# Macaron block: half-weighted MoE feed-forward, linear attention, second half-weighted MoE feed-forward

A Trainium2 kernel in raw Bass, and a series of changes to it. Each change is traced through the code, then its result is given.

The kernel runs 16 steps of 512 tokens, two steps to a pair and 18 units to a step: two shared and sixteen routed experts. For each unit the tensor engine forms gate and up products in `gateP` and `upP` from high and low halves of the operands, the scalar engine applies Silu, and the vector engine multiplies. Routed units pass through an `SU` slot and are scaled by `CB` on the vector engine or Pool into an `A` slot. The scalar engine and Pool split that slot, and four units later the tensor engine accumulates the down product into `yP`. Attention for one batch element is spread over fixed `u` positions of each of pairs 2 to 5, and counting semaphores order the engines throughout.

## The inputs

The reference program's inputs, by name, type and shape:

~~~text
L0_attn_x: float32 [4, 1024, 128]
L0_attn_Wqkv_w: float32 [384, 128]
L0_attn_Wqkv_b: float32 [384]
L0_attn_gn_w: float32 [128]
L0_attn_gn_b: float32 [128]
L0_attn_out_w: float32 [128, 128]
L0_attn_out_b: float32 [128]
L0_ffn_router_w: float32 [16, 128]
L0_ffn_bias: float32 [16]
L0_ffn_gate_w: float32 [16, 128, 128]
L0_ffn_up_w: float32 [16, 128, 128]
L0_ffn_down_w: float32 [16, 128, 128]
L0_ffn_sh_gate_w: float32 [128, 256]
L0_ffn_sh_up_w: float32 [128, 256]
L0_ffn_sh_down_w: float32 [256, 128]
~~~

## The kernel

This version passes the check below. Parts that the changes do not touch are left out, as marked.

~~~python
from contextlib import ExitStack
import concourse.bass as bass
from concourse import mybir
F32 = mybir.dt.float32
F32R = mybir.dt.float32r
U32 = mybir.dt.uint32
ALU = mybir.AluOpType
ACT = mybir.ActivationFunctionType
AX = mybir.AxisListType
P = 128
HEAD = 4
EPS = 1e-5
GROUPS, PER_GROUP = 4, 4
TOP_GROUPS, TOP_K = 2, 4
ROUTED_SCALE = 2.5
SHARED = 2
BLOCK = 512
TILES = BLOCK // P
NEAR_ZERO = 2.0 ** -24
def macaron_kernel(nc, x, Wqkv_w, Wqkv_b, gn_w, gn_b, out_w, out_b, router_w, bias,
                   gate_w, up_w, down_w, sh_gate_w, sh_up_w, sh_down_w, out):
    BATCH, SEQ, D = x.shape
    E = router_w.shape[0]
    UNITS = SHARED + E
    PAIR = 2 * UNITS
    BT = SEQ // P
    NBLK = BATCH * SEQ // BLOCK
    STEPS = 2 * NBLK
    PAIRS = STEPS // 2
    LAST = PAIRS - 1
    ATT0, ATT1 = 2, BATCH + 2
    LAG = 4
    SUS = 3
    SLOTS = 4
    POOL_WEIGHTED = (10, 13, 16)
    ESEM = 4
    CSEM = 2
    AHEAD = 10
    ROUTE_OPS = 27
    IDENT_AT = 4
    CONSTS = 12
    ATT_OPS = 20
    assert D == P and BT * P == SEQ and NBLK == 2 * BATCH and E == GROUPS * PER_GROUP
    x_v = x.rearrange("b (p j) d -> b p j d", j=BT)
    out_v = out.rearrange("b (p h j) d -> b h p j d", h=2, j=TILES)
    ctx = ExitStack()
    with ctx:
        def sb(name, shape, dt=F32):
            return ctx.enter_context(nc.sbuf_tensor(name, shape, dt))
        def pb(name):
            return ctx.enter_context(nc.psum_tensor(name, [P, 512], F32))
        def sem(name):
            return ctx.enter_context(nc.semaphore(name))
        X = sb("X", [P, BATCH * BT, P])
        W_in = sb("W_in", [P, UNITS, 3, P])
        W_hi = sb("W_hi", [P, UNITS, 3, P], F32R)
        W_lo = sb("W_lo", [P, UNITS, 3, P], F32R)
        XT = sb("XT", [P, BLOCK])
        XT_hi = sb("XT_hi", [P, 2, BLOCK], F32R)
        XT_lo = sb("XT_lo", [P, 2, BLOCK], F32R)
        S = sb("S", [P, 2, BLOCK])
        SU = sb("SU", [P, SUS, BLOCK])
        A = sb("A", [P, SLOTS, BLOCK])
        A_hi = sb("A_hi", [P, SLOTS, BLOCK], F32R)
        A_lo = sb("A_lo", [P, SLOTS, BLOCK], F32R)
        CB = sb("CB", [P, E, BLOCK])
        YT = sb("YT", [P, BLOCK])
# ... lines 68 to 73 left out
        XN = sb("XN", [P, TILES, P])
# ... lines 75 to 100 left out
        CT = sb("CT", [E * TILES, P])
# ... lines 102 to 110 left out
        RT = sb("RT", [P, E])
# ... lines 112 to 130 left out
        XA = sb("XA", [P, BT, P + 1])
        XAT = sb("XAT", [P, BT, P])
        GS = sb("GS", [P, P + 1])
# ... lines 134 to 141 left out
        AT = sb("AT", [P, P + 1])
# ... lines 143 to 165 left out
        combT = nc.dram_tensor("combT", [STEPS, E, BLOCK], F32, kind="Internal").ap()
# ... lines 167 to 193 left out
        VE = E - len(POOL_WEIGHTED)
        POOLED = len(POOL_WEIGHTED)
        def weighted_by(step, w):
            if w in POOL_WEIGHTED:
                return pool_weighted, POOLED * step + POOL_WEIGHTED.index(w) + 1
            return weighted, VE * step + sum(v not in POOL_WEIGHTED for v in range(SHARED, w + 1))
        @block.sync
        def _(sp):
# ... lines 202 to 205 left out
            for i, w in enumerate((sh_gate_w, sh_up_w)):
                sp.dma_start(W_in[:, 0:SHARED, i, :],
                             w.rearrange("d (s f) -> d s f", s=SHARED)).then_inc(w_in[0], 16)
            sp.dma_start(W_in[:, 0:SHARED, 2, :],
                         sh_down_w.rearrange("(s f) d -> f s d", s=SHARED)).then_inc(w_in[0], 16)
            for g in range(E // ESEM):
                for i, w in enumerate((gate_w, up_w, down_w)):
# ... lines 213 to 219 left out
            for dst, src in ((Wq[:, 0:P], Wqkv_w[0:P]),
# ... lines 221 to 228 left out
                             (bob[:, :], out_b.unsqueeze(0).broadcast_to([P, P]))):
                sp.dma_start(dst, src).then_inc(small_in, 16)
            def spread_weights(t, first):
                sp.wait_ge(ct_ready, t + 1)
                sp.dma_start(combT[bass.ds(t, 1)].rearrange("o e (j p) -> (o e j) p", p=P),
                             CT[:, :]).then_inc(ct_stored, 16)
                sp.wait_ge(ct_stored, 16 * (t + 1))
                for g in range(E // CSEM):
                    if not first:
                        sp.wait_ge(high_done, UNITS * (t - 1) + SHARED + (g + 1) * CSEM)
                    src = combT[bass.ds(t, 1), g * CSEM:(g + 1) * CSEM, :]
                    sp.dma_start(CB[:, g * CSEM:(g + 1) * CSEM, :],
                                 src.broadcast_to([P, CSEM, BLOCK])).then_inc(cb_in[g], 16)
            def store(t):
                sp.wait_ge(x_updated, t + 1)
                blk = t - NBLK
                dst = out_v[bass.ds(blk // 2, 1), bass.ds(blk % 2, 1)]
                sp.dma_start(dst.rearrange("b h p j d -> (b h p) j d"),
                             X[:, bass.ds(blk * TILES, TILES), :]).then_inc(stored, 16)
# ... lines 248 to 256 left out
        def _(pool):
            def split_low(unit):
                pool.wait_ge(w_hi_done, unit + 1)
                pool.tensor_tensor(W_lo[:, unit, :, :], W_in[:, unit, :, :],
                                   W_hi[:, unit, :, :].bitcast(F32),
                                   ALU.subtract).then_inc(w_lo_done, 1)
            def split_activations(n, slot):
                pool.wait_ge(high_done, n + 1)
                pool.tensor_tensor(A_lo[:, slot, :], A[:, slot, :], A_hi[:, slot, :].bitcast(F32),
                                   ALU.subtract).then_inc(low_done, 1)
            def step_rstd(t):
                pool.wait_ge(stats_seq, 4 * (t + 1))
                pool.tensor_tensor(rstd[:, :], vareps[:, :], half[:, 0:TILES],
                                   ALU.pow).then_inc(rstd_ready, 1)
                pool.wait_ge(rstd_ready, 2 * t + 1)
                pool.tensor_tensor(shift[:, :], nmean[:, :], rstd[:, :], ALU.mult).then_inc(rstd_ready, 1)
            def next_low(t, q):
                pool.wait_ge(xt_hi_ready, t + 1)
                pool.tensor_tensor(XT_lo[:, q, :], XT[:, :], XT_hi[:, q, :].bitcast(F32),
                                   ALU.subtract).then_inc(xt_lo_ready, 1)
            pool.memset(ident[:, :], 0.0).then_inc(const_seq, 1)
            pool.memset(half[:, :], -0.5).then_inc(const_seq, 1)
            pool.memset(ones[:, :], 1.0).then_inc(const_seq, 1)
            pool.wait_ge(const_seq, 3)
            pool.affine_select(out=ident[:, :], in_=ident[:, :], compare_op=ALU.not_equal, fill=1.0,
                               base=0, pattern=[[-1, P]], channel_multiplier=1).then_inc(const_seq, 1)
            step_rstd(0)
# ... lines 284 to 287 left out
            pool.iota(enum[:, :, :, :], pattern=[[0, TILES], [1, E], [0, TOP_K]], base=0,
                      channel_multiplier=0, allow_small_or_imprecise_dtypes=True).then_inc(const_seq, 1)
            pool.wait_ge(const_seq, 9)
            pool.affine_select(out=before[:, :, :, :], in_=before[:, :, :, :], compare_op=ALU.is_ge,
                               fill=0.0, base=-1, pattern=[[0, TILES], [1, GROUPS], [-1, GROUPS]],
                               channel_multiplier=0).then_inc(const_seq, 1)
            heads = blk1[:, :].rearrange("p (h c) -> p h c", c=HEAD)
            pool.affine_select(out=heads, in_=heads, compare_op=ALU.is_ge, fill=0.0, base=0,
                               pattern=[[-HEAD, P // HEAD], [0, HEAD]],
                               channel_multiplier=1).then_inc(const_seq, 1)
            pool.wait_ge(const_seq, 11)
            pool.affine_select(out=heads, in_=heads, compare_op=ALU.is_ge, fill=0.0, base=HEAD - 1,
                               pattern=[[HEAD, P // HEAD], [0, HEAD]],
                               channel_multiplier=-1).then_inc(const_seq, 1)
            def pair(p, first, attention, last):
                n = PAIR * p
                for u in range(PAIR):
                    w, s = u % UNITS, u // UNITS
                    if w in POOL_WEIGHTED:
                        pool.wait_ge(mul_done, n + u + 1)
                        pool.wait_ge(low_done, n + u + 1 - SLOTS)
                        pool.wait_ge(cb_in[(w - SHARED) // CSEM], 16 * (2 * p + s + 1))
                        pool.tensor_tensor(A[:, u % SLOTS, :], SU[:, u % SUS, :], CB[:, w - SHARED, :],
                                           ALU.mult).then_inc(pool_weighted, 1)
                    if w == 1 and not (last and s == 1):
                        step_rstd(2 * p + s + 1)
                    if w == 7 and not (last and s == 1):
                        next_low(2 * p + s + 1, (s + 1) % 2)
                    if attention and u == 5:
                        pool.wait_ge(att_seq, ATT_OPS * (p - ATT0) + 4)
                        pool.tensor_tensor(arstd[:, :], avar[:, :], half[:, :],
                                           ALU.pow).then_inc(att_pow, 1)
                        pool.wait_ge(att_pow, 3 * (p - ATT0) + 1)
                        pool.tensor_tensor(ashift[:, :], anmean[:, :], arstd[:, :],
                                           ALU.mult).then_inc(att_pow, 1)
                    if attention and u == 30:
                        pool.wait_ge(att_seq, ATT_OPS * (p - ATT0) + 15)
                        pool.tensor_tensor(grstd[:, :], gvar[:, :], half[:, 0:1],
                                           ALU.pow).then_inc(att_pow, 1)
                    if not (first and u == 0):
                        split_activations(n + u - 1, (u - 1) % SLOTS)
            for unit in range(AHEAD):
                split_low(unit)
            pair(0, True, False, False)
            for p in range(1, ATT0):
                pair(p, False, False, False)
            with pool.Fori(ATT0, ATT1) as p:
                pair(p, False, True, False)
            for p in range(ATT1, LAST):
                pair(p, False, False, False)
            pair(LAST, False, False, True)
            split_activations(PAIR * PAIRS - 1, (PAIR - 1) % SLOTS)
        @block.tensor
        def _(pe):
            def product(dst, hi_w, lo_w, hi_x, lo_x, start, stop):
                pe.matmul(dst, hi_w, hi_x, start=start, stop=False)
                pe.matmul(dst, lo_w, hi_x, start=False, stop=False)
                return pe.matmul(dst, hi_w, lo_x, start=False, stop=stop)
            def down(n, u, t):
                w = u % UNITS
                if w == 0 and not (isinstance(t, int) and t == 0):
                    pe.wait_ge(y_copied, t)
                pe.wait_ge(low_done, n + u + 1)
                product(yP[:, :], W_hi[:, w, 2, :], W_lo[:, w, 2, :], A_hi[:, u % SLOTS, :],
                        A_lo[:, u % SLOTS, :], w == 0, w == UNITS - 1).then_inc(down_done, 1)
            def transpose_back(t):
                pe.wait_ge(y_copied, t + 1)
                for j in range(TILES):
                    mm = pe.transpose(backP[:, j * P:(j + 1) * P], YT[:, j * P:(j + 1) * P], ident[:, :])
                mm.then_inc(y_back, 1)
            def transpose_next(t):
                pe.wait_ge(xn_ready, 2 * (t + 1))
                for j in range(TILES):
                    mm = pe.transpose(prepP[:, j * P:(j + 1) * P], XN[:, j, :], ident[:, :])
                mm.then_inc(xt_done, 1)
            def logits(t):
                pe.wait_ge(xt_ready, t + 1)
                for j in range(TILES):
                    mm = pe.matmul(prepP[:, j * E:(j + 1) * E], XT[:, j * P:(j + 1) * P], RT[:, :],
                                   start=True, stop=True)
                mm.then_inc(logits_done, 1)
            def transpose_weights(t):
                pe.wait_ge(route_seq, ROUTE_OPS * (t + 1))
                pe.transpose(prepP[:, 0:P], comb[:, :], ident[:, :]).then_inc(ct_done, 1)
            def attention_stage(u, b):
                v = ATT_OPS * b
                if u == 12:
                    pe.wait_ge(xa_ready, b + 1)
                    for j in range(BT):
                        mm = pe.matmul(attP[:, 0:P + 1], XA[:, j, 0:P], XA[:, j, :],
                                       start=(j == 0), stop=(j == BT - 1))
                    mm.then_inc(att_pe, 1)
                if u in (12, 15):
                    g = (u - 12) // 3
                    if g == 0:
                        pe.wait_ge(x_updated, 2 * (b + ATT0))
                    else:
                        pe.wait_ge(att_act, 6 * b + 2)
                    for j in range(TILES):
                        mm = pe.transpose(backP[:, j * P:(j + 1) * P], XA[:, g * TILES + j, 0:P], ident[:, :])
                    mm.then_inc(att_pe, 1)
                if u == 16:
                    pe.wait_ge(att_act, 6 * b + 1)
                    pe.wait_ge(att_seq, v + 5)
                    pe.matmul(attP[:, 0:P], GS[:, 0:P], WvT[:, :], start=True, stop=True)
                    pe.matmul(attP[:, P:2 * P], s_row[:, :], WvT[:, :], start=True, stop=True)
                    pe.matmul(attP[:, 2 * P:3 * P], s_row[:, :], ident[:, :],
                              start=True, stop=True).then_inc(att_pe, 1)
                if u == 19:
                    pe.wait_ge(att_seq, v + 8)
                    pe.matmul(attP[:, 0:P], WkT[:, :], P1[:, :], start=True, stop=True).then_inc(att_pe, 1)
                if u == 21:
                    pe.wait_ge(att_seq, v + 10)
                    pe.matmul(attP[:, 0:P + 1], Mm[:, :], Wq[:, :], start=True, stop=True)
                    pe.matmul(attP[:, 2 * P:3 * P], Wq[:, 0:P], Mm[:, :],
                              start=True, stop=True).then_inc(att_pe, 1)
                if u == 23:
                    pe.wait_ge(att_act, 6 * b + 5)
                    pe.matmul(attP[:, 0:P + 1], Am[:, :], Gc[:, :], start=True, stop=True).then_inc(att_pe, 1)
                if u == 26:
                    pe.wait_ge(att_seq, v + 12)
                    pe.matmul(attP[:, 2 * P:2 * P + 1], blkm[:, :], chmean[:, :],
                              start=True, stop=True).then_inc(att_pe, 1)
                if u == 29:
                    pe.wait_ge(att_seq, v + 14)
                    pe.matmul(attP[:, 3 * P:3 * P + 1], blkm[:, :], dev2[:, :],
                              start=True, stop=True).then_inc(att_pe, 1)
                if u == 32:
                    pe.wait_ge(att_seq, v + 19)
                    pe.matmul(attP[:, 0:P], ATs[:, :], WoT[:, :], start=True, stop=True)
                    pe.matmul(attP[:, P:2 * P], zb[:, :], WoT[:, :], start=True, stop=True).then_inc(att_pe, 1)
                if u == 34:
                    pe.wait_ge(att_act, 6 * b + 6)
                    pe.wait_ge(att_seq, v + 20)
                    pe.wait_ge(x_updated, 2 * (b + ATT0) + 1)
                    for g, bank in enumerate((attP, backP)):
                        for j in range(TILES):
                            mm = pe.matmul(bank[:, j * P:(j + 1) * P], XAT[:, g * TILES + j, :], Bm[:, :],
                                           start=True, stop=True)
                        mm.then_inc(att_pe, 1)
            def pair(p, first, attention, last, after=False):
                n, t0 = PAIR * p, 2 * p
                for u in range(PAIR + (LAG if last else 0)):
                    w, s = u % UNITS, u // UNITS
                    if u < PAIR:
                        if first and u < UNITS:
                            if u < AHEAD:
                                pe.wait_ge(w_lo_done, u + 1)
                            else:
                                pe.wait_ge(w_lo_late, u + 1 - AHEAD)
                        if w == 0:
                            pe.wait_ge(xt_lo_ready, t0 + s + 1)
                        for i, (dst, done, left) in enumerate(((gateP[u % 2], gate_done, silu_done),
                                                               (upP[u % 2], up_done, mul_done))):
                            if not (first and u < 2):
                                pe.wait_ge(left, n + u - 1)
                            product(dst[:, :], W_hi[:, w, i, :], W_lo[:, w, i, :], XT_hi[:, s, :],
                                    XT_lo[:, s, :], True, True).then_inc(done, 1)
                    if not (first and u < LAG):
                        down(n, u - LAG, t0 + (u - LAG) // UNITS)
                    if w == 6 and not (first and s == 0):
                        if attention and s == 1:
                            pe.wait_ge(att_act, 6 * (p - ATT0) + 3)
                        if s == 0 and after:
                            pe.wait_ge(attended, 2 * (p - ATT0 + 1))
                        transpose_back(t0 + s - 1)
                    if first and u == 1:
                        transpose_weights(0)
                    if first and u == 6:
                        pe.wait_ge(small_in, 16 * 10)
                        for i, matrix in enumerate((Wk_in, Wv_in, Wo_in)):
                            mm = pe.transpose(attP[:, i * P:(i + 1) * P], matrix[:, :], ident[:, :])
                        mm.then_inc(setup_psum, 1)
                    if not (last and s >= 1):
                        if w == 5:
                            transpose_next(t0 + s + 1)
                        if w == 7:
                            logits(t0 + s + 1)
                        if w == 16:
                            transpose_weights(t0 + s + 1)
                    if attention:
                        attention_stage(u, p - ATT0)
            pe.wait_ge(const_seq, IDENT_AT)
            pe.wait_ge(router_in, 32)
            pe.transpose(attP[:, 3 * P:3 * P + E], R_in[:, :], ident[0:E, 0:E]).then_inc(setup_psum, 1)
            transpose_next(0)
            pe.wait_ge(setup_sb, 1)
            logits(0)
            pair(0, True, False, False)
            for p in range(1, ATT0):
                pair(p, False, False, False)
            with pe.Fori(ATT0, ATT1) as p:
                pair(p, False, True, False, True)
            for p in range(ATT1, LAST):
                pair(p, False, False, False, p == ATT1)
            pair(LAST, False, False, True)
            transpose_back(STEPS - 1)
        @block.scalar
        def _(act):
            def split_high(unit):
                if unit == 0:
                    act.wait_ge(w_in[0], 48)
                if unit >= SHARED and (unit - SHARED) % ESEM == 0:
                    act.wait_ge(w_in[1 + (unit - SHARED) // ESEM], 48)
                act.copy(W_hi[:, unit, :, :], W_in[:, unit, :, :]).then_inc(w_hi_done, 1)
            def copy_y(t):
                act.wait_ge(down_done, UNITS * (t + 1))
                act.copy(YT[:, :], yP[:, :]).then_inc(y_copied, 1)
            def normalise(t, blk, half_of):
                act.wait_ge(rstd_ready, 2 * (t + 1))
                for j in range(2 * half_of, 2 * half_of + 2):
                    ins = act.activation(XN[:, j, :], X[:, bass.ds(blk * TILES + j, 1), :]
                                         .rearrange("p o d -> p (o d)"), ACT.Identity,
                                         scale=rstd[:, j:j + 1], bias=shift[:, j:j + 1])
                ins.then_inc(xn_ready, 1)
            def next_high(t, q):
                act.wait_ge(xt_ready, t + 1)
                act.copy(XT_hi[:, q, :], XT[:, :]).then_inc(xt_hi_ready, 1)
            def route_silu(t):
                act.wait_ge(route_seq, ROUTE_OPS * t + 3)
                act.activation(sil[:, :, :], lg[:, :, :], ACT.Silu).then_inc(silu_route, 1)
            def copy_weights(t):
                act.wait_ge(ct_done, t + 1)
                if not (isinstance(t, int) and t == 0):
                    act.wait_ge(ct_stored, 16 * t)
                act.copy(CT[:, :], prepP[0:E * TILES, 0:P]).then_inc(ct_ready, 1)
            def attention_stage(u, b):
                if 7 <= u < 11:
                    if u == 7:
                        act.wait_ge(att_pow, 3 * b + 2)
                    for j in range(2 * (u - 7), 2 * (u - 6)):
                        ins = act.activation(XA[:, j, 0:P], X[:, bass.ds(b * BT + j, 1), :]
                                             .rearrange("p o d -> p (o d)"), ACT.Identity,
                                             scale=arstd[:, j:j + 1], bias=ashift[:, j:j + 1])
                    if u == 10:
                        ins.then_inc(xa_ready, 1)
                if u == 13:
                    act.wait_ge(att_pe, 12 * b + 1)
                    act.copy(GS[:, :], attP[:, 0:P + 1]).then_inc(att_act, 1)
                if u in (13, 16):
                    g = (u - 13) // 3
                    act.wait_ge(att_pe, 12 * b + 2 + g)
                    act.copy(XAT[:, g * TILES:(g + 1) * TILES, :], backP[:, :]).then_inc(att_act, 1)
                if u == 22:
                    act.wait_ge(att_pe, 12 * b + 6)
                    act.copy(AT[:, :], attP[:, 0:P + 1]).then_inc(att_act, 1)
                    act.copy(Am[:, :], attP[:, 2 * P:3 * P]).then_inc(att_act, 1)
                if u == 33:
                    act.wait_ge(att_pe, 12 * b + 10)
                    act.copy(Bm[:, :], attP[:, 0:P]).then_inc(att_act, 1)
            def pair(p, first, attention, last):
                n, t0 = PAIR * p, 2 * p
                for u in range(PAIR + (LAG + 1 if last else 0)):
                    w, s = u % UNITS, u // UNITS
                    if w == LAG and not (first and s == 0):
                        copy_y(t0 + s - 1)
                    if u < PAIR:
                        act.wait_ge(gate_done, n + u + 1)
                        if not (first and u < 2):
                            act.wait_ge(mul_done, n + u - 1)
                        act.activation(S[:, u % 2, :], gateP[u % 2][:, :], ACT.Silu).then_inc(silu_done, 1)
                    if first and u == 1:
                        copy_weights(0)
                    if first and u == 7:
                        act.wait_ge(setup_psum, 2)
                        for i, matrix in enumerate((WkT, WvT, WoT)):
                            act.copy(matrix[:, :], attP[:, i * P:(i + 1) * P]).then_inc(setup_sb, 1)
                    if first and u + AHEAD < UNITS:
                        split_high(u + AHEAD)
                    if u <= PAIR and not (first and u == 0):
                        v = u - 1
                        if v % UNITS < SHARED:
                            act.wait_ge(mul_done, n + v + 1)
                        else:
                            act.wait_ge(*weighted_by(t0 + v // UNITS, v % UNITS))
                        if not (first and v < SLOTS):
                            act.wait_ge(down_done, n + v + 1 - SLOTS)
                        act.copy(A_hi[:, v % SLOTS, :], A[:, v % SLOTS, :]).then_inc(high_done, 1)
                    if not (last and s >= 1):
                        if w in (2, 3 if first and s == 0 else 4):
                            normalise(t0 + s + 1, 2 * ((p + s) % BATCH) + (1 - s), (w - 1) // 2)
                        if w == 6:
                            next_high(t0 + s + 1, (s + 1) % 2)
                        if w == 9:
                            route_silu(t0 + s + 1)
                        if w == 17:
                            copy_weights(t0 + s + 1)
                    if attention:
                        attention_stage(u, p - ATT0)
# ... lines 577 to 597 left out
        def _(dve):
            def merge_stats(seq, base, halves, nmean_out, var_out, tmp):
                dve.wait_ge(seq, base + 1)
                dve.tensor_tensor(tmp[:, 0, :], halves[:, :, 1], halves[:, :, 4], ALU.add)
                dve.tensor_tensor(tmp[:, 1, :], halves[:, :, 1], halves[:, :, 4], ALU.subtract)
                dve.tensor_tensor(tmp[:, 2, :], halves[:, :, 2], halves[:, :, 5], ALU.add).then_inc(seq, 1)
                dve.wait_ge(seq, base + 2)
                dve.tensor_scalar(nmean_out, tmp[:, 0, :], -0.5, None, ALU.mult)
                dve.scalar_tensor_tensor(tmp[:, 3, :], tmp[:, 1, :], 0.25, tmp[:, 1, :], ALU.mult, ALU.mult)
                dve.tensor_scalar(tmp[:, 4, :], tmp[:, 2, :], 1.0 / P, EPS, ALU.mult,
                                  ALU.add).then_inc(seq, 1)
                dve.wait_ge(seq, base + 3)
                dve.tensor_tensor(var_out, tmp[:, 3, :], tmp[:, 4, :], ALU.add).then_inc(seq, 1)
            def split_low(unit):
                dve.wait_ge(w_hi_done, unit + 1)
                dve.tensor_tensor(W_lo[:, unit, :, :], W_in[:, unit, :, :],
                                  W_hi[:, unit, :, :].bitcast(F32), ALU.subtract).then_inc(w_lo_late, 1)
            def stats(t, blk):
                for j in range(TILES):
                    ins = dve.bn_stats(bst[:, j, :], X[:, bass.ds(blk * TILES + j, 1), :]
                                       .rearrange("p o d -> p (o d)"))
                ins.then_inc(stats_seq, 1)
                merge_stats(stats_seq, 4 * t, bst, nmean[:, :], vareps[:, :], parts)
            def next_full(t):
                dve.wait_ge(xt_done, t + 1)
                if not (isinstance(t, int) and t == 0):
                    dve.wait_ge(xt_lo_ready, t)
                dve.tensor_copy(XT[:, :], prepP[:, :]).then_inc(xt_ready, 1)
            G16 = TILES * GROUPS
            comb_v = comb[:, 0:E * TILES].rearrange("p (e j) -> p j e", j=TILES)
            def route(t, part):
                base = ROUTE_OPS * t
                sel4 = sel[:, :, :].rearrange("p t (g i) -> p (t g) i", i=PER_GROUP)
# ... lines 631 to 696 left out
                if part == 6:
# ... lines 698 to 702 left out
                    dve.tensor_tensor(hot[:, :, :, :], enum[:, :, :, :], places,
                                      ALU.is_equal).then_inc(route_seq, 1)
                if part == 7:
                    dve.wait_ge(route_seq, base + 24)
                    dve.tensor_reduce(emask[:, :, :], hot[:, :, :, :], AX.X, ALU.add).then_inc(route_seq, 1)
# ... lines 708 to 720 left out
            def residual(t, blk):
                dve.wait_ge(y_back, t + 1)
                xb = X[:, bass.ds(blk * TILES, TILES), :].rearrange("p j d -> p (j d)")
                dve.scalar_tensor_tensor(xb, backP[:, :], 0.5, xb, ALU.mult,
                                         ALU.add).then_inc(x_updated, 1)
            def attention_stage(u, b):
                v = ATT_OPS * b
                if 1 <= u <= 4:
                    j0 = 2 * (u - 1)
                    if u == 1:
                        dve.wait_ge(x_updated, 2 * b + 2)
                    for j in (j0, j0 + 1):
                        ins = dve.bn_stats(ast[:, j, :], X[:, bass.ds(b * BT + j, 1), :]
                                           .rearrange("p o d -> p (o d)"))
                    if u == 4:
                        ins.then_inc(att_seq, 1)
                        merge_stats(att_seq, v, ast, anmean[:, :], avar[:, :], aparts)
                if u == 14:
                    dve.wait_ge(att_act, 6 * b + 1)
                    dve.tensor_scalar(s_row[:, :], ones[:, :], GS[:, P:P + 1], None,
                                      ALU.mult).then_inc(att_seq, 1)
                    dve.tensor_scalar(Gc[:, P:P + 1], GS[:, P:P + 1], 1.0 / SEQ, None, ALU.mult)
                    dve.tensor_scalar(nmu[:, :], GS[:, P:P + 1], -1.0 / SEQ / SEQ, None, ALU.mult)
                    dve.tensor_scalar(Gn[:, :], GS[:, 0:P], 1.0 / SEQ, None, ALU.mult).then_inc(att_seq, 1)
                if u == 17:
                    dve.wait_ge(att_pe, 12 * b + 4)
                    dve.wait_ge(att_seq, v + 6)
                    dve.scalar_tensor_tensor(P1[:, :], bvb[:, :], GS[:, P:P + 1], attP[:, 0:P],
                                             ALU.mult, ALU.add)
                    dve.scalar_tensor_tensor(rv[:, :], bvb[:, :], float(SEQ), attP[:, P:2 * P],
                                             ALU.mult, ALU.add).then_inc(att_seq, 1)
                    dve.scalar_tensor_tensor(Gc[:, 0:P], attP[:, 2 * P:3 * P], nmu[:, :], Gn[:, :],
                                             ALU.mult, ALU.add).then_inc(att_seq, 1)
                if u == 20:
                    dve.wait_ge(att_pe, 12 * b + 5)
                    dve.scalar_tensor_tensor(Mf[:, :], rv[:, :], bk[:, :], attP[:, 0:P],
                                             ALU.mult, ALU.add).then_inc(att_seq, 1)
                    dve.wait_ge(att_seq, v + 9)
                    dve.tensor_tensor(Mm[:, :], Mf[:, :], blk1[:, :], ALU.mult).then_inc(att_seq, 1)
                if u == 24:
                    dve.wait_ge(att_pe, 12 * b + 7)
                    dve.wait_ge(att_act, 6 * b + 5)
                    dve.tensor_tensor(quad[:, :], attP[:, 0:P], AT[:, 0:P], ALU.mult).then_inc(att_seq, 1)
                    dve.tensor_tensor(chmean[:, :], attP[:, P:P + 1], AT[:, P:P + 1],
                                      ALU.add).then_inc(att_seq, 1)
                if u == 27:
                    dve.wait_ge(att_seq, v + 12)
                    dve.tensor_reduce(chvar[:, :], quad[:, :], AX.X, ALU.add)
                    dve.wait_ge(att_pe, 12 * b + 8)
                    dve.tensor_copy(gmean[:, :], attP[:, 2 * P:2 * P + 1])
                    dve.tensor_tensor(dev[:, :], chmean[:, :], attP[:, 2 * P:2 * P + 1],
                                      ALU.subtract).then_inc(att_seq, 1)
# ... lines 773 to 802 left out
                if u == 35:
                    for g, bank in enumerate((attP, backP)):
                        xb = X[:, bass.ds(b * BT + g * TILES, TILES), :].rearrange("p j d -> p (j d)")
                        dve.wait_ge(att_pe, 12 * b + 11 + g)
                        dve.wait_ge(row_added, 2 * b + 1 + g)
                        dve.tensor_tensor(xb, bank[:, :], xb, ALU.add).then_inc(attended, 1)
            def weight(p, u, first):
                n, w, s = PAIR * p, u % UNITS, u // UNITS
                if w < SHARED or w in POOL_WEIGHTED:
                    return
                e = w - SHARED
                dve.wait_ge(mul_done, n + u + 1)
                if e % CSEM == 0 or w - 1 in POOL_WEIGHTED:
                    dve.wait_ge(cb_in[e // CSEM], 16 * (2 * p + s + 1))
                if not (first and u < SLOTS):
                    dve.wait_ge(low_done, n + u + 1 - SLOTS)
                dve.tensor_tensor(A[:, u % SLOTS, :], SU[:, u % SUS, :], CB[:, e, :],
                                  ALU.mult).then_inc(weighted, 1)
            def pair(p, first, attention, last):
                n, t0 = PAIR * p, 2 * p
                for u in range(PAIR):
                    w, s = u % UNITS, u // UNITS
                    if w in (13, 14) and not (last and s == 1):
                        dve.wait_ge(route_seq, ROUTE_OPS * (t0 + s + 1) + (21 if w == 13 else 22))
                    late = first and u == SHARED + 1
                    if not (first and u == 0) and not late:
                        weight(p, u - 1, first)
                    dve.wait_ge(silu_done, n + u + 1)
                    dve.wait_ge(up_done, n + u + 1)
                    if w < SHARED:
                        if not (first and u < SLOTS):
                            dve.wait_ge(low_done, n + u + 1 - SLOTS)
                        dst = A[:, u % SLOTS, :]
                    else:
                        if (w - SUS) in POOL_WEIGHTED:
                            dve.wait_ge(*weighted_by(t0 + s, w - SUS))
                        dst = SU[:, u % SUS, :]
                    dve.tensor_tensor(dst, upP[u % 2][:, :], S[:, u % 2, :], ALU.mult).then_inc(mul_done, 1)
                    if late:
                        weight(p, u - 1, first)
                    if w == 7 and not (first and s == 0):
                        residual(t0 + s - 1, 2 * ((p - 1 + s) % BATCH) + (1 - s))
                    if not (last and s == 1):
                        t, blk = t0 + s + 1, 2 * ((p + s) % BATCH) + (1 - s)
                        if w == 0:
                            if first and s == 0:
                                dve.wait_ge(x_rest, 16 * BATCH)
                            if not first:
                                dve.wait_ge(mul_done, n)
                            stats(t, blk)
                        if w == 6:
                            next_full(t)
                        if 8 <= w < 16:
                            route(t, w - 8)
                    if first and u + AHEAD < UNITS:
                        split_low(u + AHEAD)
                    if attention:
                        attention_stage(u, p - ATT0)
            dve.memset(comb[:, :], 0.0)
            dve.wait_ge(x_first, 16)
            stats(0, 0)
            next_full(0)
            dve.wait_ge(router_in, 32)
            dve.wait_ge(const_seq, CONSTS)
            dve.wait_ge(xt_hi_ready, 1)
            dve.tensor_tensor(XT_lo[:, 0, :], XT[:, :], XT_hi[:, 0, :].bitcast(F32),
                              ALU.subtract).then_inc(xt_lo_ready, 1)
            dve.tensor_scalar(blkm[:, :], blk1[:, :], 1.0 / HEAD, None, ALU.mult).then_inc(attended, 2)
            for part in range(8):
                if part in (5, 6):
                    dve.wait_ge(route_seq, 21 if part == 5 else 22)
                route(0, part)
            pair(0, True, False, False)
            for p in range(1, ATT0):
                pair(p, False, False, False)
            with dve.Fori(ATT0, ATT1) as p:
                pair(p, False, True, False)
            for p in range(ATT1, LAST):
                pair(p, False, False, False)
            pair(LAST, False, False, True)
            weight(LAST, PAIR - 1, False)
            residual(STEPS - 1, NBLK - 1)
_INS = ["L0_attn_x", "L0_attn_Wqkv_w", "L0_attn_Wqkv_b", "L0_attn_gn_w", "L0_attn_gn_b",
        "L0_attn_out_w", "L0_attn_out_b", "L0_ffn_router_w", "L0_ffn_bias", "L0_ffn_gate_w",
        "L0_ffn_up_w", "L0_ffn_down_w", "L0_ffn_sh_gate_w", "L0_ffn_sh_up_w", "L0_ffn_sh_down_w"]
_OUTS = [((4, 1024, 128), "float32")]
def kernel(**inputs):
# ... lines 890 to 895 left out
    for name in _INS:
        a = _np.ascontiguousarray(inputs[name])
        arrays[f"in_{name}_dram"] = a
        args.append(nc.dram_tensor(f"in_{name}_dram", a.shape, _mybir.dt.from_np(a.dtype), kind="ExternalInput").ap())
    for i, (shape, dtype) in enumerate(_OUTS):
        dt = _mybir.dt.from_np(_np.dtype(dtype))
        args.append(nc.dram_tensor(f"out_{i}_dram", shape, dt, kind="ExternalOutput").ap())
# ... lines 903 to 907 left out
~~~

## The check

Each version is built for the chip and then run in the instruction-level simulator with its race detector on. The run must end, and the outputs must be finite and agree with the reference within bounds. A version can fail by a data race (a PSUM bank conflict among them), a semaphore race, a deadlock, NaN or inf, wrong values, a read of memory that it has not written, or a refusal by the build. The simulator fills memory that was never written with NaN and refuses most reads of bytes that still belong to an earlier tile.

## Change 1, to the kernel above

~~~diff
--- before.py
+++ after.py
@@ -32,10 +32,11 @@
     LAG = 4
     SUS = 3
     SLOTS = 4
-    POOL_WEIGHTED = (10, 13, 16)
+    POOL_WEIGHTED = (8, 10, 12, 14)
     ESEM = 4
     CSEM = 2
     AHEAD = 10
+    WARM = (10, 32)
     ROUTE_OPS = 27
     IDENT_AT = 4
     CONSTS = 12
@@ -451,7 +452,7 @@
                         if s == 0 and after:
                             pe.wait_ge(attended, 2 * (p - ATT0 + 1))
                         transpose_back(t0 + s - 1)
-                    if first and u == 1:
+                    if first and u == 2:
                         transpose_weights(0)
                     if first and u == 6:
                         pe.wait_ge(small_in, 16 * 10)
@@ -467,9 +468,14 @@
                             transpose_weights(t0 + s + 1)
                     if attention:
                         attention_stage(u, p - ATT0)
+            def warm_up(transposes):
+                for _ in range(transposes):
+                    pe.transpose(backP[:, 0:P], ident[:, :], ident[:, :])
             pe.wait_ge(const_seq, IDENT_AT)
+            warm_up(WARM[0])
             pe.wait_ge(router_in, 32)
             pe.transpose(attP[:, 3 * P:3 * P + E], R_in[:, :], ident[0:E, 0:E]).then_inc(setup_psum, 1)
+            warm_up(WARM[1])
             transpose_next(0)
             pe.wait_ge(setup_sb, 1)
             logits(0)
@@ -818,6 +824,19 @@
                     dve.wait_ge(low_done, n + u + 1 - SLOTS)
                 dve.tensor_tensor(A[:, u % SLOTS, :], SU[:, u % SUS, :], CB[:, e, :],
                                   ALU.mult).then_inc(weighted, 1)
+            def multiply(p, u, first):
+                n, w, s = PAIR * p, u % UNITS, u // UNITS
+                dve.wait_ge(silu_done, n + u + 1)
+                dve.wait_ge(up_done, n + u + 1)
+                if w < SHARED:
+                    if not (first and u < SLOTS):
+                        dve.wait_ge(low_done, n + u + 1 - SLOTS)
+                    dst = A[:, u % SLOTS, :]
+                else:
+                    if (w - SUS) in POOL_WEIGHTED:
+                        dve.wait_ge(*weighted_by(2 * p + s, w - SUS))
+                    dst = SU[:, u % SUS, :]
+                dve.tensor_tensor(dst, upP[u % 2][:, :], S[:, u % 2, :], ALU.mult).then_inc(mul_done, 1)
             def pair(p, first, attention, last):
                 n, t0 = PAIR * p, 2 * p
                 for u in range(PAIR):
~~~

The change makes `POOL_WEIGHTED` `(8, 10, 12, 14)`, adds `warm_up` transposes into `backP`, moves `transpose_weights(0)` to `u == 2`, and defines `multiply` without calling it. Two things are to be checked: whether `copy_weights(0)` at `u == 1` can wait on `ct_done` without closing a cycle of waits, and whether every reuse of an `SU` slot still waits for the engine that weights it.

The scalar engine waits for `ct_done` >= 1 after its activation of unit 1. The tensor engine raises it at u = 2, behind `w_lo_done` >= 3, `silu_done` >= 1, `mul_done` >= 1 and `route_seq` >= 27. Pool's `split_low(2)` needs `w_hi_done` >= 3, and the scalar loop splits only units from 10 upward. `silu_done` 1 comes from scalar u = 0. `mul_done` 1 comes from vector u = 0, issued after all eight `route(0, part)` calls. Nothing on this chain stands behind `copy_weights(0)`, so no cycle closes.

Pool weights w = 8, 10, 12 and 14. Units w = 11, 13, 15 and 17 reuse those `SU` slots and wait for `pool_weighted` 4*step + 1 to 4*step + 4. Every other reuse, the next step's w = 2, 3, 4 after w = 17, 15, 16 included, follows a unit that the vector engine itself read, and its product waits for `silu_done` n + u + 1, which the scalar engine raises after it has waited for that unit's `weighted`.

The warm-up transposes write `backP`, first read after `y_back`. The Trainium skill, "TensorE: Matmul & The Clock Gate", has matmuls complete in program order, so `transpose_back(0)` lands last.

Verdict: it passes the check.

Result: the version passed the check.

## Change 2, on top of change 1

~~~diff
--- before.py
+++ after.py
@@ -741,14 +741,14 @@
                     if u == 4:
                         ins.then_inc(att_seq, 1)
                         merge_stats(att_seq, v, ast, anmean[:, :], avar[:, :], aparts)
-                if u == 14:
+                if u == 16:
                     dve.wait_ge(att_act, 6 * b + 1)
                     dve.tensor_scalar(s_row[:, :], ones[:, :], GS[:, P:P + 1], None,
                                       ALU.mult).then_inc(att_seq, 1)
                     dve.tensor_scalar(Gc[:, P:P + 1], GS[:, P:P + 1], 1.0 / SEQ, None, ALU.mult)
                     dve.tensor_scalar(nmu[:, :], GS[:, P:P + 1], -1.0 / SEQ / SEQ, None, ALU.mult)
                     dve.tensor_scalar(Gn[:, :], GS[:, 0:P], 1.0 / SEQ, None, ALU.mult).then_inc(att_seq, 1)
-                if u == 17:
+                if u == 18:
                     dve.wait_ge(att_pe, 12 * b + 4)
                     dve.wait_ge(att_seq, v + 6)
                     dve.scalar_tensor_tensor(P1[:, :], bvb[:, :], GS[:, P:P + 1], attP[:, 0:P],
@@ -763,7 +763,7 @@
                                              ALU.mult, ALU.add).then_inc(att_seq, 1)
                     dve.wait_ge(att_seq, v + 9)
                     dve.tensor_tensor(Mm[:, :], Mf[:, :], blk1[:, :], ALU.mult).then_inc(att_seq, 1)
-                if u == 24:
+                if u == 25:
                     dve.wait_ge(att_pe, 12 * b + 7)
                     dve.wait_ge(att_act, 6 * b + 5)
                     dve.tensor_tensor(quad[:, :], attP[:, 0:P], AT[:, 0:P], ALU.mult).then_inc(att_seq, 1)
@@ -846,17 +846,8 @@
                     late = first and u == SHARED + 1
                     if not (first and u == 0) and not late:
                         weight(p, u - 1, first)
-                    dve.wait_ge(silu_done, n + u + 1)
-                    dve.wait_ge(up_done, n + u + 1)
-                    if w < SHARED:
-                        if not (first and u < SLOTS):
-                            dve.wait_ge(low_done, n + u + 1 - SLOTS)
-                        dst = A[:, u % SLOTS, :]
-                    else:
-                        if (w - SUS) in POOL_WEIGHTED:
-                            dve.wait_ge(*weighted_by(t0 + s, w - SUS))
-                        dst = SU[:, u % SUS, :]
-                    dve.tensor_tensor(dst, upP[u % 2][:, :], S[:, u % 2, :], ALU.mult).then_inc(mul_done, 1)
+                    if not (first and u == 0):
+                        multiply(p, u, first)
                     if late:
                         weight(p, u - 1, first)
                     if w == 7 and not (first and s == 0):
@@ -891,6 +882,8 @@
                 if part in (5, 6):
                     dve.wait_ge(route_seq, 21 if part == 5 else 22)
                 route(0, part)
+                if part == 4:
+                    multiply(0, 0, True)
             pair(0, True, False, False)
             for p in range(1, ATT0):
                 pair(p, False, False, False)
~~~

The change replaces the vector engine's inline product with `multiply`, issues the first one after part 4 of the opening `route`, and moves three of its attention stages later. Two things are to be checked: whether `multiply(0, 0, True)` can get `silu_done` and `up_done` before the remaining `route` parts run, and whether the tensor engine's `att_seq` waits are met from the stages' new places.

`multiply(0, 0, True)` waits for `silu_done` >= 1 and `up_done` >= 1 and skips `low_done`, since u < SLOTS. The tensor engine's unit 0 needs `w_lo_done` >= 1 and `xt_lo_ready` >= 1, and the vector engine issues its `XT_lo[:, 0, :]` subtraction before the route loop. In the pair loop, scalar unit 0 waits only for `gate_done` >= 1. The wait for `route_seq` >= 27 stands at tensor u = 2 and the one for `ct_done` at scalar u = 1, both behind unit 0. The product is therefore served while parts 5 to 7 are unissued, and `if not (first and u == 0)` keeps `mul_done` at one per unit.

The stage at u = 16 raises `att_seq` to v + 5 and v + 6. The product before it needs `up_done` n + 17, raised in the tensor body of u = 16 ahead of `attention_stage`, which then waits for v + 5. The stage at 18 takes `att_pe` 12b + 4 and raises v + 8 for tensor u = 19, whose gate and up products wait only for unit 17's `silu_done` and `mul_done`. The stage at 25 raises v + 12 for tensor u = 26. No wait precedes its producer.

Verdict: it passes the check.

Result: the version passed the check.

## Change 3, on top of change 2

~~~diff
--- before.py
+++ after.py
@@ -741,14 +741,14 @@
                     if u == 4:
                         ins.then_inc(att_seq, 1)
                         merge_stats(att_seq, v, ast, anmean[:, :], avar[:, :], aparts)
-                if u == 16:
+                if u == 14:
                     dve.wait_ge(att_act, 6 * b + 1)
                     dve.tensor_scalar(s_row[:, :], ones[:, :], GS[:, P:P + 1], None,
                                       ALU.mult).then_inc(att_seq, 1)
                     dve.tensor_scalar(Gc[:, P:P + 1], GS[:, P:P + 1], 1.0 / SEQ, None, ALU.mult)
                     dve.tensor_scalar(nmu[:, :], GS[:, P:P + 1], -1.0 / SEQ / SEQ, None, ALU.mult)
                     dve.tensor_scalar(Gn[:, :], GS[:, 0:P], 1.0 / SEQ, None, ALU.mult).then_inc(att_seq, 1)
-                if u == 18:
+                if u == 17:
                     dve.wait_ge(att_pe, 12 * b + 4)
                     dve.wait_ge(att_seq, v + 6)
                     dve.scalar_tensor_tensor(P1[:, :], bvb[:, :], GS[:, P:P + 1], attP[:, 0:P],
@@ -763,7 +763,7 @@
                                              ALU.mult, ALU.add).then_inc(att_seq, 1)
                     dve.wait_ge(att_seq, v + 9)
                     dve.tensor_tensor(Mm[:, :], Mf[:, :], blk1[:, :], ALU.mult).then_inc(att_seq, 1)
-                if u == 25:
+                if u == 24:
                     dve.wait_ge(att_pe, 12 * b + 7)
                     dve.wait_ge(att_act, 6 * b + 5)
                     dve.tensor_tensor(quad[:, :], attP[:, 0:P], AT[:, 0:P], ALU.mult).then_inc(att_seq, 1)
~~~

The change moves three vector-engine attention stages earlier, from `u` equal to 16, 18 and 25 to 14, 17 and 24. Two things are to be checked: whether the `att_act` and `att_pe` counts awaited at the new places can be reached without progress the vector engine itself withholds, and whether each stage's reads of `GS` and `attP` fall between the write they need and the next overwrite.

At u = 14 the vector engine waits for `att_act` >= 6b + 1, the `GS` copy of scalar u = 13. Its product there has already waited for `silu_done` n + 15, which the scalar engine issues after that copy. At u = 17 it waits for `att_pe` >= 12b + 4 from tensor u = 16, which needs `att_seq` v + 5 from the stage at 14. The product awaited `up_done` n + 18, issued after that stage. At u = 24 it waits for `att_pe` 12b + 7 and `att_act` 6b + 5, from tensor u = 23 and scalar u = 22; these lean on `att_seq` v + 10 from vector u = 20. The vector work that each count depends on is already issued.

`GS` is read at 14 and 17. Its next write follows the next trip's tensor u = 12, which comes after tensor u = 19 has waited for v + 8. The third `attP` read at 17 raises v + 8, and by the Trainium skill's "PSUM — Partial Sum Buffer" the vector queue is strict FIFO. The reads at 24 end with v + 12, which tensor u = 26 awaits before writing `attP` again. Both buffers hold through their reads.

Verdict: it passes the check.

Result: the version passed the check.

## Change 4, to the kernel above

~~~diff
--- before.py
+++ after.py
@@ -303,6 +303,8 @@
                 n = PAIR * p
                 for u in range(PAIR):
                     w, s = u % UNITS, u // UNITS
+                    if first and u + AHEAD < UNITS:
+                        split_low(u + AHEAD)
                     if w in POOL_WEIGHTED:
                         pool.wait_ge(mul_done, n + u + 1)
                         pool.wait_ge(low_done, n + u + 1 - SLOTS)
@@ -326,6 +328,7 @@
                                            ALU.pow).then_inc(att_pow, 1)
                     if not (first and u == 0):
                         split_activations(n + u - 1, (u - 1) % SLOTS)
+            next_low(0, 0)
             for unit in range(AHEAD):
                 split_low(unit)
             pair(0, True, False, False)
@@ -386,7 +389,7 @@
                     for j in range(TILES):
                         mm = pe.transpose(backP[:, j * P:(j + 1) * P], XA[:, g * TILES + j, 0:P], ident[:, :])
                     mm.then_inc(att_pe, 1)
-                if u == 16:
+                if u == 17:
                     pe.wait_ge(att_act, 6 * b + 1)
                     pe.wait_ge(att_seq, v + 5)
                     pe.matmul(attP[:, 0:P], GS[:, 0:P], WvT[:, :], start=True, stop=True)
~~~

The change adds `split_low(u + AHEAD)` and `next_low(0, 0)` to the Pool program and moves one tensor-engine attention stage from `u == 16` to `u == 17`. Two things are to be checked: whether all writes of one `W_lo` unit are ordered against each other and its readers, and whether each value of `xt_lo_ready` that is awaited stands for the `XT_lo` half about to be read.

For u = 0 to 7 of the first pair Pool runs `split_low(10)` to `split_low(17)` and raises `w_lo_done`. The vector engine still runs its own `split_low(u + AHEAD)` over the same units and raises `w_lo_late`. Each waits only for `w_hi_done` >= unit + 1, and the tensor engine reads these units on `w_lo_late` alone. Eight units of `W_lo` have two unordered writers.

`next_low(0, 0)` waits for `xt_hi_ready` >= 1, writes `XT_lo[:, 0, :]` and raises `xt_lo_ready`. Before its route loop the vector engine also waits for `xt_hi_ready` >= 1, writes the same half and raises the same semaphore. Neither waits on the other, so the two writes of `XT_lo` race.

This fault is met before the one in `W_lo`, because both `XT_lo` writes stand ahead of their engine's first `pair` in FIFO queues. The count breaks as well: step 0 contributes 2, so the tensor engine's `xt_lo_ready` >= 2 for step 1 can pass before `next_low(1, 1)` has written half 1.

Verdict: it fails with a data race.

Result: the version failed with a data race.

~~~text
RaceCondition: Single-core race (core 0)
WRITE(XT_lo) without proper synchronization with prior op WRITE(XT_lo) which is DVE instruction #14, but this WRITE is only synchronized with DVE instructions through #13.
Prior Instruction I-5210 : DVE TensorTensor wait:S[xt_hi_ready]>=1 out=[dt.float32r@XT_lo_set:[[1024, 128], [1, 512]]] in=[dt.float32@XT_set:[[512, 128], [1, 512]], dt.float32@XT_hi_set:[[1024, 128], [1, 512]]] op=AluOpType.subtract  update:S[xt_lo_ready]++1
Current Instruction I-310 :  PL TensorTensor wait:S[xt_hi_ready]>=1 out=[dt.float32r@XT_lo_set:[[1024, 128], [1, 512]]] in=[dt.float32@XT_set:[[512, 128], [1, 512]], dt.float32@XT_hi_set:[[1024, 128], [1, 512]]] op=AluOpType.subtract  update:S[xt_lo_ready]++1
~~~

## Change 5, on top of change 2

~~~diff
--- before.py
+++ after.py
@@ -32,7 +32,7 @@
     LAG = 4
     SUS = 3
     SLOTS = 4
-    POOL_WEIGHTED = (8, 10, 12, 14)
+    POOL_WEIGHTED = (10, 13, 16)
     ESEM = 4
     CSEM = 2
     AHEAD = 10
@@ -741,14 +741,14 @@
                     if u == 4:
                         ins.then_inc(att_seq, 1)
                         merge_stats(att_seq, v, ast, anmean[:, :], avar[:, :], aparts)
-                if u == 16:
+                if u == 14:
                     dve.wait_ge(att_act, 6 * b + 1)
                     dve.tensor_scalar(s_row[:, :], ones[:, :], GS[:, P:P + 1], None,
                                       ALU.mult).then_inc(att_seq, 1)
                     dve.tensor_scalar(Gc[:, P:P + 1], GS[:, P:P + 1], 1.0 / SEQ, None, ALU.mult)
                     dve.tensor_scalar(nmu[:, :], GS[:, P:P + 1], -1.0 / SEQ / SEQ, None, ALU.mult)
                     dve.tensor_scalar(Gn[:, :], GS[:, 0:P], 1.0 / SEQ, None, ALU.mult).then_inc(att_seq, 1)
-                if u == 18:
+                if u == 17:
                     dve.wait_ge(att_pe, 12 * b + 4)
                     dve.wait_ge(att_seq, v + 6)
                     dve.scalar_tensor_tensor(P1[:, :], bvb[:, :], GS[:, P:P + 1], attP[:, 0:P],
@@ -763,7 +763,7 @@
                                              ALU.mult, ALU.add).then_inc(att_seq, 1)
                     dve.wait_ge(att_seq, v + 9)
                     dve.tensor_tensor(Mm[:, :], Mf[:, :], blk1[:, :], ALU.mult).then_inc(att_seq, 1)
-                if u == 25:
+                if u == 24:
                     dve.wait_ge(att_pe, 12 * b + 7)
                     dve.wait_ge(att_act, 6 * b + 5)
                     dve.tensor_tensor(quad[:, :], attP[:, 0:P], AT[:, 0:P], ALU.mult).then_inc(att_seq, 1)
~~~

The change sets `POOL_WEIGHTED` to `(10, 13, 16)` and moves three vector-engine attention stages earlier, keeping `multiply` and the warm-up transposes. Two things are to be checked: whether the `weighted` and `pool_weighted` counts and the `cb_in` waits cover every unit under the new split, and whether the stages at `u` equal to 14, 17 and 24 find their `att_act` and `att_pe` counts reachable.

With w = 10, 13 and 16 on Pool, `POOLED` is 3 and `VE` is 13. Pool adds three `pool_weighted` per step and the vector engine thirteen `weighted`, the strides that `weighted_by` uses. Pool waits for `cb_in[4]`, `cb_in[5]` and `cb_in[7]` itself. The vector engine waits for groups 0 to 7 at w = 2, 4, 6, 8, 11, 12, 14 and 17; 11 and 17 wait through `w - 1 in POOL_WEIGHTED`. The remaining vector units follow their partner's wait on the same queue. `SU` reuse at w = 13 and 16 awaits units 10 and 13. Unit 16's slot returns at u = 22, after `weight` of unit 21 has awaited `low_done` n + 18, which includes unit 16's split. Every unit is covered.

The stage at 14 needs `att_act` 6b + 1 from scalar u = 13, issued before the Silu whose `silu_done` n + 15 the product awaited. The stage at 17 needs `att_pe` 12b + 4 from tensor u = 16, fed by v + 5 from 14. The stage at 24 needs 12b + 7 and 6b + 5 from tensor u = 23 and scalar u = 22, fed by v + 10 from 20. All are reachable.

Verdict: it passes the check.

Result: the version passed the check.

## Change 6, on top of change 2

~~~diff
--- before.py
+++ after.py
@@ -304,6 +304,8 @@
                 n = PAIR * p
                 for u in range(PAIR):
                     w, s = u % UNITS, u // UNITS
+                    if first and u + AHEAD < UNITS:
+                        split_low(u + AHEAD)
                     if w in POOL_WEIGHTED:
                         pool.wait_ge(mul_done, n + u + 1)
                         pool.wait_ge(low_done, n + u + 1 - SLOTS)
@@ -327,6 +329,7 @@
                                            ALU.pow).then_inc(att_pow, 1)
                     if not (first and u == 0):
                         split_activations(n + u - 1, (u - 1) % SLOTS)
+            next_low(0, 0)
             for unit in range(AHEAD):
                 split_low(unit)
             pair(0, True, False, False)
@@ -387,7 +390,7 @@
                     for j in range(TILES):
                         mm = pe.transpose(backP[:, j * P:(j + 1) * P], XA[:, g * TILES + j, 0:P], ident[:, :])
                     mm.then_inc(att_pe, 1)
-                if u == 16:
+                if u == 17:
                     pe.wait_ge(att_act, 6 * b + 1)
                     pe.wait_ge(att_seq, v + 5)
                     pe.matmul(attP[:, 0:P], GS[:, 0:P], WvT[:, :], start=True, stop=True)
@@ -741,14 +744,14 @@
                     if u == 4:
                         ins.then_inc(att_seq, 1)
                         merge_stats(att_seq, v, ast, anmean[:, :], avar[:, :], aparts)
-                if u == 16:
+                if u == 14:
                     dve.wait_ge(att_act, 6 * b + 1)
                     dve.tensor_scalar(s_row[:, :], ones[:, :], GS[:, P:P + 1], None,
                                       ALU.mult).then_inc(att_seq, 1)
                     dve.tensor_scalar(Gc[:, P:P + 1], GS[:, P:P + 1], 1.0 / SEQ, None, ALU.mult)
                     dve.tensor_scalar(nmu[:, :], GS[:, P:P + 1], -1.0 / SEQ / SEQ, None, ALU.mult)
                     dve.tensor_scalar(Gn[:, :], GS[:, 0:P], 1.0 / SEQ, None, ALU.mult).then_inc(att_seq, 1)
-                if u == 18:
+                if u == 17:
                     dve.wait_ge(att_pe, 12 * b + 4)
                     dve.wait_ge(att_seq, v + 6)
                     dve.scalar_tensor_tensor(P1[:, :], bvb[:, :], GS[:, P:P + 1], attP[:, 0:P],
@@ -763,7 +766,7 @@
                                              ALU.mult, ALU.add).then_inc(att_seq, 1)
                     dve.wait_ge(att_seq, v + 9)
                     dve.tensor_tensor(Mm[:, :], Mf[:, :], blk1[:, :], ALU.mult).then_inc(att_seq, 1)
-                if u == 25:
+                if u == 24:
                     dve.wait_ge(att_pe, 12 * b + 7)
                     dve.wait_ge(att_act, 6 * b + 5)
                     dve.tensor_tensor(quad[:, :], attP[:, 0:P], AT[:, 0:P], ALU.mult).then_inc(att_seq, 1)
~~~

The change adds `split_low(u + AHEAD)` and `next_low(0, 0)` on Pool, moves a tensor-engine attention stage to `u == 17`, and moves three vector-engine stages earlier. Two things are to be checked: whether `xt_lo_ready` rises once per finished step of `XT_lo`, as its waiters assume, and whether any two engines writing one unit of `W_lo` are ordered by a semaphore.

At w = 0 the tensor engine waits for `xt_lo_ready` >= t0 + s + 1, thresholds 1 to 16 over the steps. The vector engine raises it once, with its subtraction into `XT_lo[:, 0, :]` before the route loop. Pool's `next_low` at w == 7 raises it for steps 1 to 15. `next_low(0, 0)` is a seventeenth increment and a second write of half 0 for step 0. Both writers of that half wait for `xt_hi_ready` >= 1 and neither awaits the other's `xt_lo_ready`, so their writes of `XT_lo` race. With step 0 counted twice, threshold 2 can also pass before `next_low(1, 1)` has filled half 1.

Units 10 to 17 of `W_lo` are written by Pool's `split_low(u + AHEAD)`, which raises `w_lo_done`, and by the vector engine's, which raises `w_lo_late`. Both wait only for `w_hi_done`, so this is a second unordered pair of writers. It is met later: the Trainium skill, "PSUM — Partial Sum Buffer", calls the vector and Pool queues strict FIFO, and on each the `XT_lo` write stands ahead of `pair(0`.

Verdict: it fails with a data race.

Result: the version failed with a data race.

~~~text
RaceCondition: Single-core race (core 0)
WRITE(XT_lo) without proper synchronization with prior op WRITE(XT_lo) which is DVE instruction #14, but this WRITE is only synchronized with DVE instructions through #13.
Prior Instruction I-5292 : DVE TensorTensor wait:S[xt_hi_ready]>=1 out=[dt.float32r@XT_lo_set:[[1024, 128], [1, 512]]] in=[dt.float32@XT_set:[[512, 128], [1, 512]], dt.float32@XT_hi_set:[[1024, 128], [1, 512]]] op=AluOpType.subtract  update:S[xt_lo_ready]++1
Current Instruction I-310 :  PL TensorTensor wait:S[xt_hi_ready]>=1 out=[dt.float32r@XT_lo_set:[[1024, 128], [1, 512]]] in=[dt.float32@XT_set:[[512, 128], [1, 512]], dt.float32@XT_hi_set:[[1024, 128], [1, 512]]] op=AluOpType.subtract  update:S[xt_lo_ready]++1
~~~

## Change 7, to the kernel above

~~~diff
--- before.py
+++ after.py
@@ -735,14 +735,14 @@
                     if u == 4:
                         ins.then_inc(att_seq, 1)
                         merge_stats(att_seq, v, ast, anmean[:, :], avar[:, :], aparts)
-                if u == 14:
+                if u == 16:
                     dve.wait_ge(att_act, 6 * b + 1)
                     dve.tensor_scalar(s_row[:, :], ones[:, :], GS[:, P:P + 1], None,
                                       ALU.mult).then_inc(att_seq, 1)
                     dve.tensor_scalar(Gc[:, P:P + 1], GS[:, P:P + 1], 1.0 / SEQ, None, ALU.mult)
                     dve.tensor_scalar(nmu[:, :], GS[:, P:P + 1], -1.0 / SEQ / SEQ, None, ALU.mult)
                     dve.tensor_scalar(Gn[:, :], GS[:, 0:P], 1.0 / SEQ, None, ALU.mult).then_inc(att_seq, 1)
-                if u == 17:
+                if u == 18:
                     dve.wait_ge(att_pe, 12 * b + 4)
                     dve.wait_ge(att_seq, v + 6)
                     dve.scalar_tensor_tensor(P1[:, :], bvb[:, :], GS[:, P:P + 1], attP[:, 0:P],
~~~

The change moves two vector-engine attention stages later: the one that writes `s_row`, `Gc`, `nmu` and `Gn` to `u == 16`, and the one that writes `P1` and `rv` to `u == 18`. Two things are to be checked: whether the tensor engine's wait for `att_seq` at `u == 16` is met without a cycle, and whether `attP` stays unchanged until the stage at `u == 18` has read it.

At u = 16 the tensor engine issues the gate and up products of unit 16 first, then `down` of unit 12 and `transpose_weights`, and only then waits in `attention_stage` for `att_seq` >= v + 5. Those earlier parts need `mul_done` n + 15, `low_done` n + 13 and the routing that the vector engine finishes at w = 15. The vector engine at u = 16 needs `up_done` n + 17, `silu_done` n + 17 and unit 13's `pool_weighted`, then `att_act` 6b + 1 from scalar u = 13. None of these stands behind the tensor engine's wait, so `s_row` is written and v + 5 arrives without a cycle.

The tensor stage at u = 16 writes `attP` columns 0 to 3P and raises `att_pe` to 12b + 4. The vector stage at u = 18 waits for that count and reads the three column blocks for `P1`, `rv` and `Gc`, raising v + 7 and v + 8. The next writer of `attP` is tensor u = 19, which waits for v + 8, the increment of the third read. The products ahead of that wait need `mul_done` n + 18, unit 17, already issued. `attP` is unchanged until read.

Verdict: it passes the check.

Result: the version passed the check.
